# A change to a kernel

A Trainium2 kernel in raw Bass. Each change is traced through the code before it is run; then its result is given, and at the end why.

## The inputs

The reference program's inputs, by name, type and shape:

~~~text
x: float32 [6250, 128]
src: int32 [106250]
dst: int32 [106250]
edge_attr_128: float32 [106250, 128]
edge_weight: float32 [106250]
L0_gnn_W1: float32 [3, 128, 128]
L0_gnn_b1: float32 [3, 128]
L0_gnn_g1: float32 [3, 128]
L0_gnn_be1: float32 [3, 128]
L0_gnn_W2: float32 [3, 128, 128]
L0_gnn_b2: float32 [3, 128]
L0_gnn_gbn: float32 [2, 128]
L0_gnn_bbn: float32 [2, 128]
L1_gnn_W1: float32 [128, 128]
L1_gnn_b1: float32 [128]
L1_gnn_W2: float32 [128, 128]
L1_gnn_b2: float32 [128]
L2_gnn_W_l: float32 [128, 128]
L2_gnn_b_l: float32 [128]
L2_gnn_W_r: float32 [128, 128]
L2_gnn_gamma: float32 [128]
L2_gnn_beta: float32 [128]
L3_gnn_W_pool: float32 [128, 128]
L3_gnn_b_pool: float32 [128]
L3_gnn_W1_self: float32 [128, 128]
L3_gnn_W1_neigh: float32 [128, 128]
L3_gnn_b1: float32 [128]
L3_gnn_W2_self: float32 [128, 128]
L3_gnn_W2_neigh: float32 [128, 128]
L3_gnn_b2: float32 [128]
~~~

## The kernel

This version passes the check below. Parts that the changes do not touch are left out, as marked.

~~~python
import numpy as np
from contextlib import ExitStack
import concourse.bass as bass
from concourse import mybir
N = 6250
E = 106250
D = 128
GT = 8
G = 2 * -(-E // (2 * 128 * GT))
T = G * GT
EP = T * 128
GE = GT * 128
W = 128
NR = N + 150
BLK = 625
NBLK = N // BLK
TN = 125
TPB = BLK // TN
# ... lines 19 to 22 left out
CJ = 640
SUBJ = 5
NSUB = 10
NPAN = 4
HALF = 375
TW = SUBJ * BLK
NTURN = 4
# ... lines 30 to 44 left out
def build_program(nc, a, out):
    F32, I32, BF16 = mybir.dt.float32, mybir.dt.int32, mybir.dt.bfloat16
    ALU, ACT, AX = mybir.AluOpType, mybir.ActivationFunctionType, mybir.AxisListType
    ctx = ExitStack()
    with ctx:
# ... lines 50 to 63 left out
        X = sb("X", [128, N])
        HH = sb("HH", [128, 6400])
        AA = sb("AA", [128, 6400])
        BB = sb("BB", [128, 6400])
        H, A, B = HH[:, 0:N + W], AA[:, 0:N + W], BB[:, 0:N]
        DEG = sb("DEG", [128, N + W])
        WS = H
        PAN = sb("PAN", [128, 6400])
        gbuf = [PAN[:, b * GT * D:(b + 1) * GT * D].rearrange("p (k f) -> p k f", k=GT) for b in range(2)]
        sel = [PAN[:, (2 + b) * GT * W:(3 + b) * GT * W].rearrange("p (k f) -> p k f", k=GT) for b in range(2)]
        panel = [PAN[:, :].bitcast(BF16)[:, u * SUBJ * CJ:(u + 1) * SUBJ * CJ].rearrange("p (j d) -> p j d", j=SUBJ)
                 for u in range(NPAN)]
        turned_panel = [w.rearrange("p j d -> p (j d)")[:, 0:TW] for w in panel]
        turned_tile = [w.rearrange("p (j d) -> p j d", j=SUBJ) for w in turned_panel]
        stage = [X[:, :].bitcast(BF16)[:, u * TW:(u + 1) * TW].rearrange("p (t k n) -> p t k n", t=TPB, n=TN)
                 for u in range(NTURN)]
# ... lines 80 to 83 left out
        SSB = sb("SSB", [128, 2 * BLK])
        SS = [SSB[:, b * BLK:(b + 1) * BLK] for b in range(2)]
        ST = [sb(f"ST{b}", [128, TPB, D]) for b in range(2)]
# ... lines 87 to 97 left out
        ones = sb("ones", [128, 128])
# ... lines 99 to 132 left out
        wt = {n: weights[:, i, :] for i, n in enumerate(wnames)}
        vec = {n: vectors[:, i:i + 1] for i, n in enumerate(vnames)}
# ... lines 135 to 140 left out
        bias_raw = ST[1].rearrange("p j f -> p (j f)")[0:1, :]
# ... lines 142 to 148 left out
        bias_end = SSB[0:TN, 3 * D:4 * D]
        end_rows_of = [BB[0:TN, d * TPB * D:(d + 1) * TPB * D].rearrange("p (j f) -> p j f", f=D) for d in range(NBLK)]
        lengths = SSB[:, 2 * D:2 * D + N // TN]
# ... lines 152 to 166 left out
        src_h = DEG[0:G, 2128:2128 + KRW].bitcast(I32)
        row_i = row_h[:, 128:128 + GE]
        prev_i = row_h[:, 127:127 + GE]
        key_row = DEG[0:G, 3408:3408 + KRW]
        row_pen = DEG[0:G, 4688:4688 + GE]
        in_sums = DEG[0:TN, 5728:5728 + NBLK * NBLK * TPB].rearrange("p (c j) -> p c j", c=NBLK)
        in_mat = [AA[0:TN, 5000 + b * BLK:5000 + (b + 1) * BLK].rearrange("p (j n) -> p j n", n=TN) for b in range(2)]
        near_w, near_k, same, before, behind = (BB[0:G, j * KRW:(j + 1) * KRW] for j in range(5))
        near_i = near_k.bitcast(I32)
        unit_w = SSB[0:G, 0:GE]
        sums = SSB[0:TN, 0:NBLK * NBLK * TPB].rearrange("p (c j) -> p c j", c=NBLK)
        scale_mat = [SS[b][0:TN, :].rearrange("p (j n) -> p j n", n=TN) for b in range(2)]
        KR = [BB[:, b * KRW:b * KRW + KRS] for b in range(2)]
        share_at = spare[:, :].bitcast(I32)
        share = dst_f
        KW = [[BB[:, (2 * b + j) * KRW:(2 * b + j) * KRW + KRS] for j in range(2)] for b in range(2)]
        share_key = BB[:, 4 * KRW:4 * KRW + T]
        share_junk = [BB[:, 4 * KRW + T + 128 * j:4 * KRW + T + 128 * (j + 1)].bitcast(BF16)[:, 0:NEAR]
                      for j in range(3)] + [ST[0][:, j, :].bitcast(BF16)[:, 0:NEAR] for j in range(5)]
        h_rows = HH[:, :].rearrange("p (j f) -> p j f", f=D)
        wpanel = [w.rearrange("p (j d) -> p j d", j=SUBJ)
# ... lines 188 to 194 left out
        left = [AA[:, b * 640:(b + 1) * 640].rearrange("p (j f) -> p j f", f=D) for b in range(2)]
        PS = ctx.enter_context(nc.psum_tensor("PS", [128, 4096], F32))
# ... lines 197 to 200 left out
        dense_ps = [[PS[:, 1024 * b + 512 * h:1024 * b + 512 * h + n] for h, n in ((0, HALF), (1, BLK - HALF))]
                    for b in range(2)]
        degree_ps = [PS[:, 2048 + 512 * h:2048 + 512 * h + n] for h, n in ((0, HALF), (1, BLK - HALF))]
# ... lines 204 to 211 left out
        part_ps = [PS[:, 3072 + 512 * h:3072 + 512 * h + n] for h, n in ((0, HALF), (1, BLK - HALF))]
# ... lines 213 to 244 left out
        panel_in = [sem(f"panel_in{u}") for u in range(NPAN)]
        panel_used = sem("panel_used")
        panel_summed = sem("panel_summed")
# ... lines 248 to 251 left out
        turned_out = [sem(f"turned_out{u}") for u in range(NTURN)]
        in_diag = sem("in_diag")
        in_full = sem("in_full")
        in_kept = sem("in_kept")
# ... lines 256 to 274 left out
        dense_taken = sem("dense_taken")
# ... lines 276 to 330 left out
        ss_ready = sem("ss_ready")
        ss_kept = sem("ss_kept")
        rows_full = sem("rows_full")
        rows_staged = sem("rows_staged")
# ... lines 335 to 349 left out
        def cols(i, b):
            return bass.ds(i * (2 * BLK) + b * BLK, BLK)
        def tiles(i, b, ahead=0):
            return bass.ds(i * (2 * GT) + (b + ahead) * GT, GT)
# ... lines 354 to 358 left out
        def pool_gather(pool, source):
            for g in range(G):
                if g > 1:
                    pool.wait_ge(rows_weighed, g - 1)
                for k in range(GT):
                    t = g * GT + k
                    nc.gpsimd.indirect_dma_start(
                        out=gbuf[g % 2][:, k, :], out_offset=None, in_=source,
                        in_offset=bass.IndirectOffsetOnAxis(ap=src_i[:, t:t + 1], axis=0),
                    ).then_inc(gathered[g % 2], 16)
        def piece(of, c):
            return of[bass.ds(c, 1), 0:128 * CROW].rearrange("a (p f) -> (a p) f", p=128)
        def load_panel(eng, n, of, i, b, s, also=None):
            u = b * NSUB + s
            need = i * (2 * NSUB) + (NBLK * NSUB * n + u + 1)
            if also is not None:
                need = eng.snap(need, min_val=1, max_val=NBLK * NSUB * (n + 1))
                eng.wait_ge(also, need)
            eng.wait_ge(panel_used, need)
            eng.dma_start(panel[u % NPAN].rearrange("p j d -> p (j d)"),
                          piece(of, i * 2 + b)[:, s * SUBJ * CJ:(s + 1) * SUBJ * CJ]).then_inc(panel_in[u % NPAN], 16)
        def sp_turned_panels(sp, n):
            with sp.Fori(0, NBLK // 2) as i:
                for b in range(2):
                    for s in range(NSUB):
                        u = b * NSUB + s
                        sp.wait_ge(panel_used, i * (2 * NSUB) + (NBLK * NSUB * n + u + 1))
                        sp.dma_start(turned_panel[u % NPAN],
                                     turned[bass.ds(i * 2 + b, 1), :, s * TW:(s + 1) * TW].rearrange("a p f -> (a p) f")
                                     ).then_inc(panel_in[u % NPAN], 16)
        def sp_panels(sp, n, of, also=None):
            with sp.Fori(0, NBLK // 2) as i:
                for b in range(2):
                    for s in range(NSUB):
                        load_panel(sp, n, of, i, b, s, also)
        def pe_first_dense(pe):
            uses = 2 * NSUB // NPAN
            with pe.Fori(0, NBLK // 2) as i:
                for b in range(2):
                    pe.wait_ge(dense_taken, i * 2 + (b + 1))
                    for s in range(NSUB):
                        u = b * NSUB + s
                        pe.wait_ge(xp_ready, s + 1)
                        pe.wait_ge(panel_in[u % NPAN], i * (16 * uses) + 16 * (u // NPAN + 1))
                        for j in range(SUBJ):
                            for part in range(3):
                                for h, (lo, w) in enumerate(((0, HALF), (HALF, BLK - HALF))):
                                    nc.tensor.matmul(dense_ps[b][h], xpart[part][0:TN, s * SUBJ + j, :],
                                                     panel[u % NPAN][0:TN, j, lo:lo + w],
                                                     start=(s == 0 and j == 0 and part == 0), stop=False)
                        for t in range(TPB):
                            m = (u * TPB + t) % 4
                            pe.wait_ge(turn_taken, i * (2 * NSUB * TPB) + (u * TPB + t + 1))
                            for j in range(SUBJ):
                                last = nc.tensor.transpose(turn_ps[m][0:TN, j, 0:TN],
                                                           panel[u % NPAN][0:TN, j, t * TN:(t + 1) * TN],
                                                           ident_h[0:TN, 0:TN])
                            last.then_inc(turn_full, 1)
                    add_own(dense_ps[b], lambda t: bass.ds(i * (2 * TPB) + (b * TPB + t), 1)).then_inc(dense_full, 1)
        def add_own(to, tile):
            for t in range(TPB):
                h, lo = (0, t * TN) if t < 3 else (1, t * TN - HALF)
                for part in range(3):
                    last = nc.tensor.matmul(to[h][:, lo:lo + TN],
# ... lines 423 to 429 stand in the diff
                pe.wait_ge(ready[0], ready[1] + c + 1)
                pe.wait_ge(lin_taken, NBLK * lin + c + 2)
                for k, (w, src) in enumerate(terms):
                    for lo, hi in ((0, 512), (512, BLK)):
                        last = nc.tensor.matmul(lin_ps[:, lo:hi], wt[w], src[:, c * BLK + lo:c * BLK + hi],
                                                start=(k == 0), stop=(k == len(terms) - 1))
                last.then_inc(lin_full, 1)
            for c in range(NBLK):
                b = c % 2
                if scales:
                    pe.wait_ge(scale_diag, c + 1)
                    pe.wait_ge(scale_kept, c + 2)
                    for h, (lo, w) in enumerate(((0, HALF), (HALF, BLK - HALF))):
                        last = nc.tensor.matmul(degree_ps[h], ones[0:TN, :], SS[b][0:TN, lo:lo + w],
                                                start=True, stop=True)
                    last.then_inc(scale_full, 1)
# ... lines 446 to 460 stand in the diff
                    pe.wait_ge(panel_in[u % NPAN], 16 * (uses * (NBLK // 2) * n + u // NPAN + 1))
                    for j in range(SUBJ):
                        for part in range(3):
                            for h, (lo, w) in enumerate(((0, HALF), (HALF, BLK - HALF))):
                                last = nc.tensor.matmul(dense_ps[b][h], xpart[part][0:TN, s * SUBJ + j, :],
                                                        (turned_tile if scales else panel)[u % NPAN][0:TN, j, lo:lo + w],
                                                        start=(s == 0 and j == 0 and part == 0),
                                                        stop=(not own and s == NSUB - 1 and j == SUBJ - 1
                                                              and part == 2))
                    last.then_inc(panel_used, 1)
                if own:
                    add_own(dense_ps[b], lambda t: slice(c * TPB + t, c * TPB + t + 1)).then_inc(dense_full, 1)
            linear(NBLK - 1)
            pe.wait_ge(lin_taken, NBLK * (lin + 1) + 2)
        def act_linear_chunk(act, lin, c, func, bias, dst):
            act.wait_ge(lin_full, NBLK * lin + c + 1)
            nc.scalar.activation(dst[:, c * BLK:(c + 1) * BLK], lin_ps, func, bias=vec[bias]).then_inc(lin_taken, 1)
        def keep_dense(act, n, i, b):
            act.wait_ge(dense_full, NBLK * n + i * 2 + (b + 1))
            for h, (lo, w) in enumerate(((0, HALF), (HALF, BLK - HALF))):
                at = bass.ds(i * (2 * BLK) + (b * BLK + lo), w)
                last = nc.scalar.activation(A[:, at], dense_ps[b][h], ACT.Copy)
            last.then_inc(dense_taken, 1)
# ... lines 484 to 494 left out
        def share_loads(act, n):
            for g in range(loads_begun[0], loads_begun[0] + n):
# ... lines 497 to 499 left out
                for row, to in ((key_rows[g:g + 1, 1:1 + KRS], KW[b][0]),
                                (share_rows[0:1, g * GE + 1:g * GE + 1 + KRS], KW[b][1])):
                    act.dma_start(to, bass.AP(row.tensor, row.offset, [[1, 128], [1, KRS]])).then_inc(kw_in[b], 16)
# ... lines 503 to 505 left out
        def keep_degrees(act, c):
            act.wait_ge(in_full, c + 1)
            for h, (lo, w) in enumerate(((0, HALF), (HALF, BLK - HALF))):
                last = nc.scalar.activation(DEG[:, c * BLK + lo:c * BLK + lo + w], degree_ps[h], ACT.Copy)
            last.then_inc(in_kept, 1)
        def act_dense(act, n):
# ... lines 512 to 535 left out
            blank_slices(act, ZEROS_AT[f"taken{n}"])
        def zero_piece(act, c):
            zeros = SSB[:, 0:1000].bitcast(BF16).unsqueeze(1).to_broadcast([128, CROW // 2000, 2000])
# ... lines 539 to 546 left out
        def act_build(act):
# ... lines 548 to 554 left out
            def groups_done(i, b):
                need = act.value_load(gneed_i[0:1, bass.ds(i * 2 + b, 1)], min_val=1, max_val=G)
                act.wait_ge(built, need)
            def turn_panel(i, b, s):
                u = b * NSUB + s
                if not isinstance(i, int) or u >= NTURN:
                    act.wait_ge(turned_out[u % NTURN], i * (16 * 2 * NSUB // NTURN) + 16 * (u // NTURN))
                for t in range(TPB):
                    m = (u * TPB + t) % 4
                    act.wait_ge(turn_full, i * (2 * NSUB * TPB) + (u * TPB + t + 1))
                    nc.scalar.activation(stage[u % NTURN][0:TN, t, :, :], turn_ps[m][0:TN, :, 0:TN], ACT.Copy,
                                         accum_out=in_sums[:, s, bass.ds(i * (2 * TPB) + (b * TPB + t), 1)]
                                         ).then_inc(turn_taken, 1)
                act.sem_inc(panel_used, 1)
                act.wait_ge(turn_taken, i * (2 * NSUB * TPB) + (u * TPB + TPB + 4))
                act.dma_start(turned[s:s + 1, :, bass.ds(i * (2 * TW) + b * TW, TW)].rearrange("a p f -> (a p) f"),
                              stage[u % NTURN].rearrange("p t k n -> p (t k n)")).then_inc(turned_out[u % NTURN], 16)
            def chunk(i, b):
                groups_done(i, b)
                loads(i, b, range(NPAN))
                for s in range(NSUB):
                    turn_panel(i, b, s)
                    if s + NPAN < NSUB:
                        loads(i, b, (s + NPAN,))
# ... lines 579 to 585 left out
            act.wait_ge(dense_taken, NBLK + 2)
# ... lines 587 to 591 left out
        def sp_build(sp, late_loads):
            def keys_in(i, b):
                sp.wait_ge(kr_used, i * 2 + (b + 1))
                row = key_rows[bass.ds(i * 2 + b, 1), 1:1 + KRS]
                sp.dma_start(KR[b], bass.AP(row.tensor, row.offset, [[1, 128], [1, KRS]])).then_inc(kr_in[b], 16)
# ... lines 597 to 600 left out
            sp.dma_start(blank.rearrange("p (m f) -> p m f", m=8),
                         SSB[:, 0:800].unsqueeze(1).to_broadcast([128, 8, 800])).then_inc(blank_out, 16)
            for at in (0, EP + 128):
                sp.dma_start(share_rows[0:1, at:at + 128], SSB[0:1, 0:128]).then_inc(share_rows_out, 16)
            zeros = SSB[:, 0:800].unsqueeze(1).to_broadcast([128, 4, 800])
# ... lines 606 to 614 left out
        def pool_build(pool):
# ... lines 616 to 618 left out
            def one_group(i, b, planned):
                g = pool.snap(group, min_val=1, max_val=G)
                need = pool.value_load(zneed_i[0:1, bass.ds(i * 2 + b, 1)], min_val=1, max_val=NBLK)
                pool.wait_ge(zeroed, need)
                if planned:
                    panels = pool.value_load(pneed_i[0:1, bass.ds(i * 2 + b, 1)], min_val=NPAN,
                                             max_val=NPAN + NBLK * NSUB)
# ... lines 626 to 628 left out
                for k in range(GT):
                    nc.gpsimd.indirect_dma_start(
                        out=counts_flat, out_offset=bass.IndirectOffsetOnAxis(ap=idx_slot[b][:, k:k + 1], axis=0),
# ... lines 632 to 638 left out
        def pool_shares(pool):
            late = GT * shares_read((1,))
            need = pool.value_load(zneed_i[0:1, 0:1], min_val=1, max_val=NBLK)
            for g in range(G):
# ... lines 643 to 645 left out
                for t in range(g * GT, (g + 1) * GT):
                    if t > 2:
                        pool.wait_ge(shares_out[t % 3], 16 * (t // 3))
                    if t >= late:
                        pool.wait_ge(panel_used, NPAN + 3 * NBLK * NSUB + (t - late) * 2 * NBLK * NSUB // (T - late))
                    else:
                        pool.wait_ge(panel_used, NPAN + NBLK * NSUB + NSUB + t * (2 * NBLK - 1) * NSUB // late)
                    nc.gpsimd.indirect_dma_start(
                        out=shares_flat, out_offset=bass.IndirectOffsetOnAxis(ap=share_at[:, t:t + 1], axis=0),
# ... lines 655 to 681 left out
        def dve_late_plan(dve):
# ... lines 683 to 685 left out
            placed_after(dve, nc.vector.tensor_reduce(out=gneed_f[:, :], in_=under, axis=AX.X, op=ALU.add))
# ... lines 687 to 694 left out
            placed_after(dve, nc.vector.tensor_scalar(since, since, 0.0, float(NSUB), ALU.max, ALU.min))
            placed_after(dve, nc.vector.tensor_reduce(out=pneed_f, in_=since, axis=AX.X, op=ALU.add))
            placed_after(dve, nc.vector.tensor_scalar(pneed_i[:, :], pneed_f, float(NPAN), None, ALU.add))
# ... lines 698 to 728 left out
        def split_rows(dve, n, rows, rest, i, b, at, taken, value):
            step = 2 * NBLK * n + i * 4 + 2 * b
            nc.vector.tensor_copy(xpart[0][0:TN, at, :], rows).then_inc(split_chain, 1)
            dve.wait_ge(split_chain, step + 1)
            nc.vector.tensor_tensor(out=rest, in0=rows, in1=xpart[0][0:TN, at, :], op=ALU.subtract).then_inc(taken, 1)
            dve.wait_ge(taken, value)
            nc.vector.tensor_copy(xpart[1][0:TN, at, :], rest).then_inc(split_chain, 1)
# ... lines 736 to 747 stand in the diff
            junk = [ST[k // 3].rearrange("p j f -> p (j f)").bitcast(BF16)[:, (k % 3) * 384:(k % 3) * 384 + NEAR]
                    for k in range(6)] + [equal_to[:, 0:NEAR], equal_to[:, 384:384 + NEAR]]
            def one_group(i, b):
                at = lambda k, n: bass.ds(i * (2 * GT) + (b * GT + k), n)
                step = lambda j: i * 8 + (4 * b + j)
                dve.wait_ge(kr_in[b], i * 16 + 16)
                for k in range(GT):
# ... lines 755 to 782 left out
            for i in range(NBLK // 2):
                for b in range(2):
                    one_group(i + 1, b)
                    at = slice((2 * i + b) * TPB, (2 * i + b + 1) * TPB)
                    split_rows(dve, 0, x_rows[:, at, :], x_rows[:, at, :], i, b, at, rows_split, i * 2 + (b + 1))
# ... lines 788 to 826 left out
        def dve_in_degrees(dve):
            def spread(c):
                dve.wait_ge(in_kept, c + 1)
                nc.vector.tensor_tensor(
                    out=in_mat[c % 2], in0=ident[0:TN, 0:TN].unsqueeze(1).to_broadcast([TN, TPB, TN]),
                    in1=rin[0:TN, c * TPB:(c + 1) * TPB].unsqueeze(2).to_broadcast([TN, TPB, TN]),
                    op=ALU.mult).then_inc(in_diag, 1)
            dve.wait_ge(turn_taken, NBLK * NSUB * TPB + 4)
            nc.vector.tensor_reduce(out=rin[0:TN, :], in_=in_sums.rearrange("p c j -> p j c"), axis=AX.X, op=ALU.add)
# ... lines 836 to 854 left out
        def dve_split_biases(dve):
            dve.wait_ge(bias_in, 16)
            nc.vector.tensor_scalar(ident_2, ident[:, :], 2.0, None, ALU.mult)
            nc.vector.tensor_copy(bias_parts[0], bias_raw).then_inc(bias_split, 1)
            dve.wait_ge(bias_split, 1)
            nc.vector.tensor_tensor(out=bias_raw, in0=bias_raw, in1=bias_parts[0], op=ALU.subtract).then_inc(bias_split, 1)
            dve.wait_ge(bias_split, 2)
            nc.vector.tensor_copy(bias_parts[1], bias_raw).then_inc(bias_split, 1)
            dve.wait_ge(bias_split, 3)
            nc.vector.tensor_tensor(out=bias_parts[2], in0=bias_raw, in1=bias_parts[1], op=ALU.subtract
# ... lines 865 to 876 stand in the diff
            nc.vector.tensor_reduce(out=rdeg[0:TN, :], in_=sums.rearrange("p c j -> p j c"), axis=AX.X, op=ALU.add)
            dve.drain()
            nc.vector.tensor_scalar(rdeg[0:TN, :], rdeg[0:TN, :], 1.0, None, ALU.max)
            dve.drain()
            nc.vector.reciprocal(rdeg[0:TN, :], rdeg[0:TN, :])
            dve.drain()
            dve_stats_chunk(dve, 4, NBLK - 1, A)
        def dve_mean(dve):
            def scale(i, b):
                nc.vector.tensor_tensor(
                    out=scale_mat[b], in0=ident[0:TN, 0:TN].unsqueeze(1).to_broadcast([TN, TPB, TN]),
                    in1=rdeg[0:TN, bass.ds(i * (2 * TPB) + b * TPB, TPB)].unsqueeze(2).to_broadcast([TN, TPB, TN]),
                    op=ALU.mult).then_inc(scale_diag, 1)
            def mean(i, b):
                dve.wait_ge(scale_kept, i * 2 + (b + 3))
                dve.wait_ge(panel_used, NPAN + NBLK * NSUB * 3 + i * (2 * NSUB) + (b + 1) * NSUB)
                for h, (lo, w) in enumerate(((0, HALF), (HALF, BLK - HALF))):
                    at = bass.ds(i * (2 * BLK) + (b * BLK + lo), w)
# ... lines 895 to 905 left out
        def dve_in_mean(dve):
            for c in range(NBLK):
                if c > 1:
                    dve_stats_chunk(dve, 6, c - 2, B)
                dve.wait_ge(panel_used, NPAN + NBLK * NSUB * 4 + (c + 1) * NSUB)
# ... lines 911 to 913 left out
        def degree_mean(dve, c):
            for h, (lo, w) in enumerate(((0, HALF), (HALF, BLK - HALF))):
                at = slice(c * BLK + lo, c * BLK + lo + w)
# ... lines 917 to 930 left out
        def pe_back(pe, s, c, ps, free):
# ... lines 932 to 934 left out
            for t in range(TPB):
                last = nc.tensor.transpose(ps[:, t, :], ST[c % 2][0:TN, t, :], ident[0:TN, 0:TN])
            last.then_inc(y_back, 1)
        def pe_unit_rows(pe):
            def rows(c):
# ... lines 940 to 947 left out
            rows(0)
            rows(1)
            for c in range(NBLK):
                pe_back(pe, 0, c, back_ps[c % 2], max(c - 1, 0))
                if c + 2 < NBLK:
                    rows(c + 2)
            pe.wait_ge(y_kept, NBLK)
        def pe_mean_rows(pe):
            def rows(c):
# ... lines 957 to 964 left out
            rows(0)
            rows(1)
            for c in range(NBLK):
                pe_back(pe, 1, c, back_ps[c % 2], NBLK + c - 1)
                if c + 2 < NBLK:
                    rows(c + 2)
            pe.wait_ge(y_kept, 2 * NBLK)
        def pe_pool_rows(pe):
            def rows(c):
# ... lines 974 to 982 left out
            def pooled(c):
# ... lines 984 to 986 left out
                for t in range(TPB):
                    to = pool_ps[0:TN, t * 128:(t + 1) * 128]
                    nc.tensor.matmul(to, X[:, node_cols(c, t)], wt["L3_W_pool"], start=True, stop=False)
                    last = add_bias(to, 2)
                last.then_inc(pool_made, 1)
            rows(0)
            rows(1)
            for c in range(NBLK):
                pe_back(pe, 2, c, back_ps[0], 2 * NBLK + c)
                if c + 2 < NBLK:
                    rows(c + 2)
# ... lines 998 to 1006 left out
        def act_normalize(act, s, c, split=True):
# ... lines 1008 to 1011 left out
            for t in range(TPB):
                last = nc.scalar.activation(ST[b][0:TN, t, :], y_tile(c, t) if s else ST[b][0:TN, t, :], ACT.Identity,
                                            bias=row_mv[0:TN, b, t, 0:1], scale=row_sd[0:TN, b, t:t + 1])
            last.then_inc(y_normed, 1)
            if split:
                act.wait_ge(y_normed, NBLK * s + c + 1)
                nc.scalar.activation(xpart[0][0:TN, c * TPB:(c + 1) * TPB, :], ST[b][0:TN, :, :], ACT.Copy
                                     ).then_inc(y_hi, 1)
        def act_keep_x(act, s, c):
            act.wait_ge(y_back, NBLK * s + c + 1)
            nc.scalar.activation(X[:, c * BLK:(c + 1) * BLK].rearrange("p (j n) -> p j n", j=TPB),
# ... lines 1023 to 1099 left out
        def dve_unit_rows(dve):
            def sums(c):
# ... lines 1102 to 1169 left out
        def pe_last(pe):
# ... lines 1171 to 1191 left out
            def part(u, h):
                c = u // NBLK
                lo, w = ((0, HALF), (HALF, BLK - HALF))[h]
# ... lines 1195 to 1327 left out
        def dve_last(dve):
# ... lines 1329 to 1345 left out
            def take_part(u, h):
                lo, w = ((0, HALF), (HALF, BLK - HALF))[h]
# ... lines 1348 to 1367 left out
            def end_sum(d):
                b = d % 2
                dve.wait_ge(end_scaled, d + 1)
                rows = end_rows_of[d]
# ... lines 1372 to 1430 left out
        def sp_last(sp):
# ... lines 1432 to 1434 left out
            def load_wpanel(u):
# ... lines 1436 to 1438 left out
                sp.dma_start(wpanel[u % NWP].rearrange("p j d -> p (j d)"),
                             piece(shares, d)[:, c * SUBJ * CJ:(c + 1) * SUBJ * CJ]).then_inc(wpanel_in[u % NWP], 16)
# ... lines 1441 to 1478 left out
        def pe_linear(pe, n, terms, after_src=None, free=None):
# ... lines 1480 to 1516 left out
        def pe_linear_rows(pe, n, r, w, src):
# ... lines 1518 to 1523 left out
            pe.wait_ge(rows_staged, NBLK * (r + 1) + 2)
        def act_affine(act, m, src, dst=None, ss=None):
# ... lines 1526 to 1532 left out
            def block_of(i, b):
                act.wait_ge(rows_full, NBLK * ss + i * 2 + (b + 1))
                act.wait_ge(ss_kept, NBLK * ss + i * 2 + (b + 1))
# ... lines 1536 to 1538 left out
        def dve_stats_chunk(dve, lin, c, src):
            dve.wait_ge(lin_taken, NBLK * lin + c + 3)
            for h, (lo, w) in enumerate(((0, 313), (313, 312))):
                nc.vector.bn_stats(stats[:, 2 * c + h, :], src[:, c * BLK + lo:c * BLK + lo + w]).then_inc(stats_done, 1)
# ... lines 1543 to 1562 left out
        def pe_row(pe, r, i, b):
            pe.wait_ge(ss_ready, NBLK * r + i * 2 + (b + 1))
            pe.wait_ge(rows_staged, NBLK * r + i * 2 + (b + 1))
            for j in range(TPB):
                last = nc.tensor.transpose(row_ps[b][0:TN, j * 128:(j + 1) * 128],
                                           SS[b][:, j * TN:(j + 1) * TN], ident[:, :])
            last.then_inc(rows_full, 1)
        def pe_rows(pe, r):
            with pe.Fori(0, NBLK // 2) as i:
                for b in range(2):
                    pe_row(pe, r, i, b)
            pe.wait_ge(rows_staged, NBLK * (r + 1) + 2)
        def act_row(act, r, i, b):
# ... lines 1576 to 1578 left out
            nc.scalar.activation(ST[b][0:TN, :, :], row_ps[b][0:TN, :].rearrange("p (j f) -> p j f", j=TPB),
                                 ACT.Copy).then_inc(rows_staged, 1)
        def sp_rows(sp, r, where):
            with sp.Fori(0, NBLK // 2) as i:
                for b in range(2):
                    sp.wait_ge(rows_staged, NBLK * r + i * 2 + (b + 3))
                    sp.dma_start(where[cols(i, b), :].rearrange("(j p) f -> p j f", p=TN),
                                 ST[b][0:TN, :, :]).then_inc(rows_out[b], 16)
        def dve_rownorm(dve, k, r, term, after, twice=False, by_length=False, pieces=None):
# ... lines 1588 to 1599 left out
            def normalize(i, b):
# ... lines 1601 to 1636 left out
                last.then_inc(rows_staged, 1)
                if pieces is not None:
                    done = (pieces - 2) * NBLK + i * 2 + (b + 1)
                    dve.wait_ge(rows_staged, NBLK * r + i * 2 + (b + 3))
# ... lines 1641 to 1643 left out
        def act_rownorm(act, k, r, into=None, by_length=False):
# ... lines 1645 to 1649 left out
            def keep(i, b):
                act.wait_ge(back_full, NBLK * k + i * 2 + (b + 3))
                nc.scalar.activation(into[:, cols(i, b)].rearrange("p (j n) -> p j n", j=TPB), back_ps[b],
                                     ACT.Copy).then_inc(ss_kept, 1)
            in_pairs(act, root, keep if r < 7 else lambda i, b: None)
        def pe_rownorm(pe, k, r, kept=0):
            def back(i, b):
                pe.wait_ge(rows_staged, NBLK * r + i * 2 + (b + 3))
                pe.wait_ge(ss_kept, NBLK * kept + i * 2 + (b + 1))
# ... lines 1659 to 1662 left out
            if r < 7:
                pe.wait_ge(ss_kept, NBLK * (kept + 1) + 2)
# ... lines 1665 to 1674 left out
        def pe_squares(pe):
            with pe.Fori(0, NBLK // 2) as i:
                for b in range(2):
                    pe.wait_ge(sq_ready, i * 2 + (b + 1))
                    pe.wait_ge(sd_ready, i * 2 + (b + 1))
                    block_matmul(blk_ps[b], ones[:, :], A, i, b, True, True).then_inc(norm_full, 1)
# ... lines 1681 to 1694 left out
        def dve_times(dve, dst, other, op, tell, after=None):
# ... lines 1696 to 1701 left out
        def dve_keep(dve, r):
            with dve.Fori(0, NBLK // 2) as i:
                for b in range(2):
                    dve.wait_ge(ss_ready, NBLK * r + i * 2 + (b + 1))
                    nc.vector.tensor_copy(A[:, cols(i, b)], SS[b][:, :]).then_inc(ss_kept, 1)
            dve.wait_ge(ss_kept, NBLK * (r + 1) + 2)
# ... lines 1708 to 1774 left out
        def _(sp):
# ... lines 1776 to 1781 left out
            def late_loads():
# ... lines 1783 to 1786 left out
                sp.dma_start(table[N:NR, :].rearrange("(p r) f -> p (r f)", p=75),
                             SSB[0:75, 0:2 * D]).then_inc(pen_out, 16)
            def usual(sp):
# ... lines 1790 to 1792 left out
                for u in range(NTURN):
                    sp.wait_ge(turned_out[u], 16 * NBLK * NSUB // NTURN)
                sp_panels(sp, 1, counts)
                sp_panels(sp, 2, counts, also=panel_summed)
                sp.wait_ge(panel_summed, 3 * NBLK * NSUB + NPAN)
# ... lines 1798 to 1801 left out
            def general(sp):
                late_loads()
                sp.dma_start(X[:, :], a["x_t"]).then_inc(loaded, 16)
# ... lines 1805 to 1810 left out
        def _(pool):
# ... lines 1812 to 1825 left out
            nc.gpsimd.memset(X[:, :].bitcast(BF16)[:, 0:NTURN * TW], 0.0).then_inc(stage_ready, 1)
# ... lines 1827 to 1850 left out
        def _(act):
# ... lines 1852 to 1880 left out
            def general_rest():
# ... lines 1882 to 1887 left out
                act_rownorm(act, 0, 2, into=X)
                act_linear(act, 6, ACT.Relu, "L1_b1", dst=B)
                act_linear(act, 7, ACT.Identity, "L1_b2", dst=A)
                act_rownorm(act, 1, 3, into=X)
# ... lines 1892 to 1894 left out
                act_rownorm(act, 2, 4, into=X)
# ... lines 1896 to 1902 left out
        def _(dve):
            link(dve, nc.vector.memset(tick[:, 2:4], 0.0))
            for c in (summed, placed, msg_full, scanned, lin_taken, rows_full, rows_staged, ss_kept, back_full,
                      sd_ready, scaled, yT_kept, dense_taken, scale_kept, kr_used, in_kept):
                dve.sem_inc(c, 2)
            dve.sem_inc(rev_kept, 1)
            dve.sem_inc(panel_summed, 2 * NBLK * NSUB + NPAN)
            dve.sem_inc(panel_used, NPAN)
            dve.sem_inc(turn_taken, 4)
            nc.vector.memset(SSB[:, :], 0.0).then_inc(source_zero, 1)
            nc.vector.memset(ones_h[:, :], 1.0)
            nc.vector.memset(DEG[:, N:N + W], 1.0)
            nc.vector.memset(ones[:, :], 1.0)
# ... lines 1916 to 1923 left out
            link(dve, nc.vector.tensor_reduce(out=least, in_=dst_f[:, :].rearrange("p (g k) -> p g k", k=GT),
                                              axis=AX.X, op=ALU.min))
            link(dve, nc.vector.tensor_reduce(out=most, in_=dst_f[:, :].rearrange("p (g k) -> p g k", k=GT),
                                              axis=AX.X, op=ALU.max))
            dve.sem_inc(lohi_done, 1)
            link(dve, nc.vector.tensor_tensor(out=row_pen, in0=row_i, in1=prev_i, op=ALU.is_lt))
            link(dve, nc.vector.tensor_reduce(out=lohi[0:G, 2:3], in_=row_pen, axis=AX.X, op=ALU.add))
            dve.wait_ge(lohi_ps, 1)
            link(dve, nc.vector.tensor_reduce(out=lohi[0:G, 1:2], in_=PS[0:G, 128:256], axis=AX.X, op=ALU.max))
            link(dve, nc.vector.tensor_reduce(out=lohi[0:G, 0:1], in_=PS[0:G, 0:128], axis=AX.X, op=ALU.min))
# ... lines 1934 to 1944 left out
            link(dve, nc.vector.tensor_reduce(out=long_seg[:, :], in_=far, axis=AX.X, op=ALU.max))
# ... lines 1946 to 1959 left out
            link(dve, nc.vector.tensor_reduce(out=plan_f[:, NBLK - 1:NBLK], in_=plan_f[:, 0:NBLK - 1], axis=AX.X,
# ... lines 1961 to 1971 left out
            link(dve, nc.vector.tensor_reduce(out=zneed_f, in_=beyond, axis=AX.X, op=ALU.add))
# ... lines 1973 to 1979 left out
            def first_general():
                dve.wait_ge(loaded, 16 * 6)
                dve.wait_ge(pen_out, 32)
                dve_general(dve, 0, a["dst_flat"], src_i, extra=DEG, start=X)
# ... lines 1984 to 1986 left out
            dve_batchnorm(dve, 0, "L0_g1_0", "L0_be1_0")
            dve_stats(dve, 1, 1, B)
            dve_batchnorm(dve, 1, "L0_gbn_0", "L0_bbn_0")
            def usual_rest():
                dve_split(dve, 0)
                dve_in_degrees(dve)
                dve_batchnorm(dve, 2, "L0_g1_1", "L0_be1_1")
# ... lines 1994 to 2000 stand in the diff
                dve_mean(dve)
                dve_mean_rows(dve)
                dve_in_mean(dve)
                dve_batchnorm(dve, 5, "L2_gamma", "L2_beta")
                dve_pool_rows(dve)
                dve_last(dve)
            def general_rest():
# ... lines 2008 to 2030 left out
                dve.wait_ge(ss_kept, 3 * NBLK + 2)
# ... lines 2032 to 2036 left out
                dve.wait_ge(ss_kept, 4 * NBLK + 2)
# ... lines 2038 to 2046 left out
                dve.wait_ge(ss_kept, 5 * NBLK + 2)
# ... lines 2048 to 2050 left out
        def _(pe):
# ... lines 2052 to 2058 left out
            nc.tensor.matmul(PS[:, 512 + G:512 + 2 * G], lohi[0:G, 1:2].to_broadcast([G, 128]), ident[0:G, 0:G],
                             start=True, stop=True).then_inc(base_ps, 1)
            pe.wait_ge(lohi_done, 3)
            nc.tensor.matmul(PS[0:1, 1024:1025], lohi[0:G, 3:4], ones[0:G, 0:1], start=True, stop=False)
            nc.tensor.matmul(PS[0:1, 1024:1025], long_seg[:, :], ones[:, 0:1],
                             start=False, stop=True).then_inc(flag_ps, 1)
            load_flag(pe)
# ... lines 2066 to 2079 stand in the diff
                pe_dense(pe, 4, 6, [("L2_W_l", A), ("L2_W_r", X)], (lin_src, 3 * NBLK), taken=(lin_src, 3 * NBLK - 1),
                         own=False)
# ... lines 2082 to 2087 stand in the diff
                pe_rows(pe, 1)
                pe_general(pe, 2)
                pe_linear(pe, 4, [("L0_W1_2", A)], after_src=(lin_src, 2 * NBLK))
                pe_linear(pe, 5, [("L0_W2_2", A)], after_src=(aff_done, 2 * NBLK))
                pe_squares(pe)
                pe_rownorm(pe, 0, 2, kept=2)
                pe_general(pe, 3)
# ... lines 2095 to 2098 left out
                pe_linear(pe, 8, [("L2_W_l", A), ("L2_W_r", X)], after_src=(lin_src, 3 * NBLK), free=(lin_src, 4 * NBLK))
                pe_rownorm(pe, 2, 4, kept=4)
                pe_linear_rows(pe, 9, 5, "L3_W_pool", X)
                pe_general(pe, 5)
                pe_linear(pe, 10, [("L3_W1_self", X), ("L3_W1_neigh", A)], after_src=(lin_src, 4 * NBLK))
# ... lines 2104 to 2125 left out
def kernel(**inputs):
# ... lines 2127 to 2132 left out
    def by_partition(x):
        rows = np.zeros((128, N // TN, D), x.dtype)
        rows[:TN] = x.reshape(N // TN, TN, D).transpose(1, 0, 2)
        return rows.reshape(128, -1)
# ... lines 2137 to 2143 left out
    pick = lambda name, m: np.asarray(inputs[name]) if m is None else np.asarray(inputs[name])[m]
    arrays = {
# ... lines 2146 to 2158 left out
        "weights": np.ascontiguousarray(np.stack(
            [pick(n, m).T if t else pick(n, m) for n, m, t in WEIGHTS.values()], axis=1)),
        "bias_rows": np.concatenate([pick("L0_gnn_b2", 2)] + [pick(n, None) for n in ("L1_gnn_b2", "L3_gnn_b_pool", "L3_gnn_b1", "L3_gnn_b2")])[None].copy(),
        "vectors": np.ascontiguousarray(np.stack([pick(n, m) for n, m in VECTORS.values()], axis=1)),
# ... lines 2163 to 2169 left out
~~~

## The check

Each version is built for the chip and then run in the instruction-level simulator with its race detector on. The run must end, and the outputs must be finite and agree with the reference within bounds. A version can fail by a data race, a semaphore race, a deadlock, NaN or inf, wrong values, a read of memory that it has not written, or a refusal by the build. The simulator fills memory that was never written with NaN and refuses most reads of bytes that still belong to an earlier tile.

## Change 1, to the kernel above

~~~diff
--- before.py
+++ after.py
@@ -423,7 +423,7 @@
                                             xpart[part][0:TN, tile(t), :].rearrange("p a f -> p (a f)"),
                                             ident_h[0:TN, 0:TN], start=False, stop=(part == 2 and t in (2, 4)))
             return last
-        def pe_dense(pe, n, lin, terms, ready, taken=None, degrees=False, scales=False, own=True):
+        def pe_dense(pe, n, lin, terms, ready, taken=None, degrees=False, scales=False, own=True, rows=None):
             taken = (dense_taken, NBLK * n + 1) if taken is None else taken
             uses = 2 * NSUB // NPAN
             def linear(c):
@@ -446,15 +446,21 @@
                     pe.wait_ge(yT_kept, c + 1)
                 else:
                     pe.wait_ge(taken[0], taken[1] + c)
-                if degrees:
-                    pe.wait_ge(in_diag, c + 1)
-                    pe.wait_ge(in_kept, c + 2)
-                    for h, (lo, w) in enumerate(((0, HALF), (HALF, BLK - HALF))):
-                        last = nc.tensor.matmul(degree_ps[h], ones[0:TN, :],
-                                                AA[0:TN, 5000 + b * BLK + lo:5000 + b * BLK + lo + w], start=True, stop=True)
-                    last.then_inc(in_full, 1)
                 for s in range(NSUB):
                     u = c * NSUB + s
+                    if rows is not None and not c:
+                        for r in {0: (0, 1), NSUB - 1: ()}.get(s, (s + 1,)):
+                            pe_row(pe, rows, r // 2, r % 2)
+                        if s == NSUB - 1:
+                            pe.wait_ge(rows_staged, NBLK * (rows + 1) + 2)
+                    if degrees and s == (1 if c else NSUB - 1):
+                        pe.wait_ge(in_diag, c + 1)
+                        pe.wait_ge(in_kept, c + 2)
+                        for h, (lo, w) in enumerate(((0, HALF), (HALF, BLK - HALF))):
+                            last = nc.tensor.matmul(degree_ps[h], ones[0:TN, :],
+                                                    AA[0:TN, 5000 + b * BLK + lo:5000 + b * BLK + lo + w],
+                                                    start=True, stop=True)
+                        last.then_inc(in_full, 1)
                     if s == 3 and c:
                         linear(c - 1)
                     pe.wait_ge(xp_ready, NBLK * n + s + 1)
@@ -736,12 +742,25 @@
             dve.wait_ge(split_chain, step + 2)
             nc.vector.tensor_tensor(out=xpart[2][0:TN, at, :], in0=rest, in1=xpart[1][0:TN, at, :],
                                     op=ALU.subtract).then_inc(xp_ready, 1)
+        def dve_split_block(dve, r, i, b):
+            dve.wait_ge(rows_staged, NBLK * r + i * 2 + (b + 3))
+            split_rows(dve, r + 1, ST[b][0:TN, :, :], left[b][0:TN, :, :], i, b,
+                       bass.ds(i * (2 * TPB) + b * TPB, TPB), ss_kept, NBLK * r + i * 2 + (b + 3))
         def dve_split(dve, r):
             with dve.Fori(0, NBLK // 2) as i:
                 for b in range(2):
-                    dve.wait_ge(rows_staged, NBLK * r + i * 2 + (b + 3))
-                    split_rows(dve, r + 1, ST[b][0:TN, :, :], left[b][0:TN, :, :], i, b,
-                               bass.ds(i * (2 * TPB) + b * TPB, TPB), ss_kept, NBLK * r + i * 2 + (b + 3))
+                    dve_split_block(dve, r, i, b)
+        def sum_panel(dve, c, p):
+            u = c * NSUB + p
+            dve.wait_ge(panel_in[u % NPAN], 16 * (50 + u // NPAN + 1))
+            nc.vector.tensor_reduce(out=sums[:, c, p * SUBJ:(p + 1) * SUBJ],
+                                    in_=panel[u % NPAN][0:TN, :, 0:BLK], axis=AX.X, op=ALU.add
+                                    ).then_inc(panel_summed, 1)
+        def dve_split_and_sum(dve):
+            for c in range(NBLK):
+                dve_split_block(dve, 1, c // 2, c % 2)
+                if c > 1:
+                    sum_panel(dve, 0, c - 2)
         def dve_build(dve):
             dve_places(dve)
             x_rows = AA[0:TN, :].rearrange("p (j f) -> p j f", f=D)
@@ -865,12 +884,8 @@
                                     ).then_inc(bias_split, 1)
         def dve_row_sums(dve):
             for c in range(NBLK):
-                for p in range(NSUB):
-                    u = c * NSUB + p
-                    dve.wait_ge(panel_in[u % NPAN], 16 * (50 + u // NPAN + 1))
-                    nc.vector.tensor_reduce(out=sums[:, c, p * SUBJ:(p + 1) * SUBJ],
-                                            in_=panel[u % NPAN][0:TN, :, 0:BLK], axis=AX.X, op=ALU.add
-                                            ).then_inc(panel_summed, 1)
+                for p in range(0 if c else NBLK - 2, NSUB):
+                    sum_panel(dve, c, p)
                     if c and p == NSUB // 2:
                         dve_stats_chunk(dve, 4, c - 1, A)
             dve.wait_ge(panel_summed, 3 * NBLK * NSUB + NPAN)
@@ -1994,7 +2009,7 @@
                 dve_keep_units(dve)
                 dve_stats(dve, 3, 3, B)
                 dve_batchnorm(dve, 3, "L0_gbn_1", "L0_bbn_1")
-                dve_split(dve, 1)
+                dve_split_and_sum(dve)
                 dve_row_sums(dve)
                 dve_batchnorm(dve, 4, "L0_g1_2", "L0_be1_2")
                 dve_unit_rows(dve)
@@ -2066,14 +2081,12 @@
             either(pe, lambda: pe_first_dense(pe), lambda: pe_general(pe, 0))
             pe_linear(pe, 0, [("L0_W1_0", A)], after_src=(lin_src, 0))
             pe_linear(pe, 1, [("L0_W2_0", A)], after_src=(aff_done, 0))
-            pe_rows(pe, 0)
             def usual_rest():
-                pe_dense(pe, 1, 2, [("L0_W1_1", A)], (dense_taken, NBLK + 2), degrees=True)
+                pe_dense(pe, 1, 2, [("L0_W1_1", A)], (dense_taken, NBLK + 2), degrees=True, rows=0)
                 pe_units(pe)
                 pe_linear(pe, 3, [("L0_W2_1", A)], after_src=(aff_done, NBLK))
                 pe.wait_ge(unit_kept, 1)
-                pe_rows(pe, 1)
-                pe_dense(pe, 2, 4, [("L0_W1_2", A)], (dense_taken, 2 * NBLK + 2))
+                pe_dense(pe, 2, 4, [("L0_W1_2", A)], (dense_taken, 2 * NBLK + 2), rows=1)
                 pe_unit_rows(pe)
                 pe_dense(pe, 3, 5, [("L1_W1", A)], (yT_kept, 2), scales=True, own=False)
                 pe_mean_rows(pe)
@@ -2082,6 +2095,7 @@
                 pe_pool_rows(pe)
                 pe_last(pe)
             def general_rest():
+                pe_rows(pe, 0)
                 pe_general(pe, 1)
                 pe_linear(pe, 2, [("L0_W1_1", A)], after_src=(lin_src, NBLK))
                 pe_linear(pe, 3, [("L0_W2_1", A)], after_src=(aff_done, NBLK))
~~~

### Trace

1. The diff in order.
 - `pe_dense` gains `rows=None`. The degree matmuls (`degree_ps`, PS columns 2048 on, banks 4 and 5; `in_diag`, `in_kept`, `in_full`) move inside the `s` loop, to s=9 for c=0 and s=1 afterwards. For c=0 the loop also issues `pe_row` (`SS`, `row_ps`, `ss_ready`, `rows_staged`, `rows_full`).
 - `dve_split_block` is factored out of `dve_split`. `sum_panel` is factored out of `dve_row_sums` (`panel`, `sums`, `panel_in`, `panel_summed`).
 - `dve_split_and_sum` is new: after split block c, for c>1, it sums panel c-2 of chunk 0.
 - `dve_row_sums` starts chunk 0 at p=8.
 - `usual_rest` calls `dve_split_and_sum` instead of `dve_split(dve, 1)`.
 - `pe_rows(pe, 0)` leaves the common path and goes to `general_rest`. `pe_rows(pe, 1)` becomes `rows=1`.

2. Which rows does PE transpose inside the loop? `{0: (0, 1), NSUB - 1: ()}.get(s, (s + 1,))` gives rows 0 and 1 at s=0, row 2 at s=1, row 5 at s=4, row 9 at s=8 and none at s=9. Ten rows are each done once, with b = r % 2. At s=9 PE waits `rows_staged` at 10*rows+12, which is the initial 2 plus ten stagings. The removed `pe_rows` ended with that same wait, so it is kept.

3. Can PE and DVE block each other over those rows? The matmuls at s wait `xp_ready` at 10n+s+1, which needs split block s, which needs row s staged. Row s was issued at s-1, or at s=0 for rows 0 and 1. `pe_row` of block k waits `rows_staged` at 10r+k+1; with 2 at the start, that is block k-2 staged, plus one more already counted for k-1 once indices are aligned. Correction: initial 2 plus k-1 stagings make k+1, so blocks 0 to k-2 are staged. That frees `row_ps[b]`. No cycle appears in the printed lines; the body of `act_row` is partly left out.

4. Does the moved degree block wait on something that now comes later? At c=0, s=9, DVE must have issued `spread(0)`, which follows `dve_split(dve, 0)`. Split block 9 needs row 9, issued at s=8, so it completes. For c=1 the block comes at s=1, after only five more tile matmul sets, whose `panel_in` comes from SP and whose `xp_ready` is already full. The `taken` wait still precedes it and `linear(c - 1)` at s=3 still follows. `in_mat[b]` sits at AA 5000 to 6249, and `keep_dense` of chunk 8 writes AA 5000 to 5624 only after `dense_full`, which trails the degree matmul on PE; the Trainium skill's TensorE page says matmuls complete in program order. That holds.

5. Does `keep_dense` for c=0 hit `left`, which is AA 0 to 1279? `dense_full` for chunk 0 needs all ten `xp_ready` increments of the pass, and each is posted by the last op of its split block. The splits have finished with `left` by then.

6. Are the panels that `sum_panel` reads available? For n=2, u=0 SP waits `panel_used` and `panel_summed` at 201. `panel_summed` starts at 204, so panels 0 to 3 load early. `sum_panel(dve, 0, 0)` waits `panel_in[0]` at 16*51=816, the 51st load of slot 0. Panel 4 needs 205 of both counters: PE must finish s=0 and DVE must sum panel 0. DVE asks for panel 4 at c=6, after split block 6, by which time panel 0 is summed and PE has passed s=0. Panel 7 at c=9 is similar. No deadlock here.

7. Where does the new sum write, and who else holds those bytes then? `sums = SSB[0:TN, 0:NBLK * NBLK * TPB]` is SSB[0:125, 0:500]; with 50 values per chunk, `sums[:, 0, p * SUBJ:(p + 1) * SUBJ]` is SSB[0:125, 5p:5p+5]. `SS = [SSB[:, b * BLK:(b + 1) * BLK] for b in range(2)]` puts SS[0] at SSB[:, 0:625]. The two overlap. Before the change every `sum_panel` came after `dve_split(dve, 1)` had finished, so all ten row blocks had been staged out of SS.

8. Is SS still live when the sum runs now? Row blocks of r=1 pass through SS[b]: `pe_row` transposes `SS[b][:, j * TN:(j + 1) * TN]` after `ss_ready`. The refill is gated in `block_of` by `rows_full` and `ss_kept` at NBLK*ss+i*2+b+1. For block 4 (i=2, b=0) that is 15 on both.
 - `rows_full` starts at 2, so 15 means row block 2 has been transposed.
 - `split_rows` posts `ss_kept` from its second op; split block 2 brings it to 10*1+2*1+0+3=15.
 So ACT is free to fill SS[0] with block 4 as soon as that subtraction of split block 2 completes, while DVE is still in the rest of that split and then starts `sum_panel(dve, 0, 0)`.

9. Does anything order that write against `sum_panel(dve, 0, 0)`? Its only wait is `panel_in[0]` at 816, already reachable from step 6. It comes after split block 2, with no wait on block 4. ACT's printed waits name no `panel_summed`. PE then reads SS[0] for block 4 at s=3 with waits `ss_ready` and `rows_staged`, neither tied to the sum. So ACT writing SSB[:, 0:625], PE reading it, and DVE writing SSB[0:125, 0:5] have no order. The architecture page of the Trainium skill states that engines run in parallel and that unsynchronised access to the same memory is a hazard.

10. Could an unseen wait in `act_affine` save it? Two lines there are left out after the printed waits, but the values fail under any order. Block 8 also fills SS[0]; its `ss_kept` need is 19, posted only by split block 6, and DVE reaches split block 6 after summing panels 0 to 3. Those sums, in SSB columns 0 to 19, are therefore overwritten by block 8 before `rdeg` reads `sums`. If instead a sum lands between ACT's fill and PE's transpose, the features themselves are spoiled.

11. The rest of the DVE change: chunk 0 sums p=0..7 come in `dve_split_and_sum` (c=2..9), then p=8, 9 in `dve_row_sums`. That makes 100 increments, reaching 3*100+4=304 as its final wait asks. The counts agree.

12. Weighing: the loop reordering and counters hold up, but the early sums share SSB with SS[0] while row blocks 4, 6 and 8 still pass through it. The overlap is unordered from the first early sum, so the race detector should report ACT or PE against DVE on SSB before any output is compared. Wrong degree values would be the second consequence.

Verdict before the run: it fails with a data race (chance of passing: 4 in 100).

### Result

The version failed with a data race.

~~~text
RaceCondition: Single-core race (core 0)
WRITE(SSB) without proper synchronization with prior op WRITE(SSB) which is Activation instruction #975, but this WRITE is only synchronized with Activation instructions through #974.
Prior Instruction I-12447 : ACT Activation out=[dt.float32@SSB_set:[[1250, 128], [1, 625]]] in=[dt.float32@BB_set:R[Activation_tmp_12445][[6400, 128], [1, 625]], dt.float32@cf_set+4:[[5, 128], [1, 1]], dt.float32@cf_set+3:[[5, 128], [1, 1]], 0] func=ActivationFunctionType.Relu  update:S[ss_ready]++1
Current Instruction I-17480 : DVE TensorReduce wait:S[panel_in0]>=816 out=[dt.float32@SSB_set:[[1250, 125], [1, 5]]] in=[dt.bfloat16@PAN_set:[[12800, 125], [640, 5], [1, 625]]] op=AluOpType.add axis=AxisListType.X  update:S[panel_summed]++1
~~~

## Trying a fix

Steps 7 to 9 found this: the DVE TensorReduce of the message is `sum_panel(dve, 0, 0)`, writing five columns of SSB under `panel_in0` at 816, and ACT #975 is a fill of `SS[0]` posting `ss_ready`. Early sums need bytes outside `SSB` until the last row block has left `SS[0]`.

~~~diff
--- before.py
+++ after.py
@@ -176,4 +176,5 @@
         unit_w = SSB[0:G, 0:GE]
         sums = SSB[0:TN, 0:NBLK * NBLK * TPB].rearrange("p (c j) -> p c j", c=NBLK)
+        head_sums = AA[0:TN, 5000:5000 + (NBLK - 2) * SUBJ]
         scale_mat = [SS[b][0:TN, :].rearrange("p (j n) -> p j n", n=TN) for b in range(2)]
         KR = [BB[:, b * KRW:b * KRW + KRS] for b in range(2)]
@@ -754,5 +755,6 @@
             u = c * NSUB + p
             dve.wait_ge(panel_in[u % NPAN], 16 * (50 + u // NPAN + 1))
-            nc.vector.tensor_reduce(out=sums[:, c, p * SUBJ:(p + 1) * SUBJ],
+            to = head_sums if c == 0 and p < NBLK - 2 else sums[:, c, :]
+            nc.vector.tensor_reduce(out=to[:, p * SUBJ:(p + 1) * SUBJ],
                                     in_=panel[u % NPAN][0:TN, :, 0:BLK], axis=AX.X, op=ALU.add
                                     ).then_inc(panel_summed, 1)
@@ -884,4 +886,7 @@
                                     ).then_inc(bias_split, 1)
         def dve_row_sums(dve):
+            dve.wait_ge(panel_summed, 2 * NBLK * NSUB + NPAN + NBLK - 2)
+            nc.vector.tensor_copy(sums[:, 0, 0:(NBLK - 2) * SUBJ], head_sums)
+            dve.drain()
             for c in range(NBLK):
                 for p in range(0 if c else NBLK - 2, NSUB):
~~~

The eight early sums go to AA columns 5000 to 5039, past `left`, which `keep_dense` fills only for chunk 8. They are copied into `sums` after split block 9, whose `rows_staged` wait covers every use of `SS[0]`. The copy waits for 204 + 8 = 212, and the drain orders it before `rdeg`. Counts of `panel_summed` stay the same. The main risk is a left-out use of those AA columns, or a second fault hidden by the first; neither seems likely. Chance of passing: 82 in 100.

The patched version passed the check.

The run confirms the chunk 0 detour: eight early sums outside `SSB`, then the wait at 212, the copy and the drain. It was not run on a chip, and which of these parts is needed was not tested singly. The patch cures the fault. The order it adds is the wait at 212 before the copy and the drain after it, which also holds back the sums that follow. All eight early sums stay early; the price is one small copy with that wait and drain. The printed code shows no second place to mend.

## Why change 1 failed

Before the change, `dve_row_sums` ran only after `dve_split` had split all ten blocks, each staged out of SS by then. No wait took the place of that order. The result on a chip would be harmed too (not run): the Trainium skill's architecture page calls unsynchronised access a real hazard, and by the code block 8 always overwrites the sums of panels 0 to 3.

The trace in hindsight. The forecast was right, and steps 7 to 9 decided it. Step 3 first counts "one more already counted for k-1", which is false; its own correction, blocks 0 to k-2, is right. Another slip is in step 10: "Two lines there are left out" after the printed waits; the mark gives "lines 1536 to 1538", three. Step 8 leaned on those lines for ACT being free to fill `SS[0]`; the message settles that no hidden wait orders the pair. The recounts of 15, 19, 205, 304 and 816 hold. The second consequence, block 8 overwriting columns 0 to 19, is gone from the patched version, where the early sums wait in AA and are copied after split block 9; so is the danger to the features.

To carry over. When work is moved earlier to overlap another phase, list every name that shares bytes with its output, and check that waits or explicit drains, direct or through other engines, put the new write after each earlier use of those bytes and the last read of its result before each later write to them, as with `sums` and `SS` in SSB, and then `in_mat` and `A` in AA.
